# A change to a kernel

A Trainium2 kernel in raw Bass. Each change is traced through the code before it is run; then its result is given, and at the end why.

## The inputs

From the reference program:

~~~python
kernel_name = 'mk_prb_d2_jaxref_r8_d135a6'
~~~

The reference program's inputs, by name, type and shape:

~~~text
L0_attn_x: float32 [4, 512, 128]
L0_attn_Wq: float32 [128, 128]
L0_attn_Wk: float32 [128, 128]
L0_attn_Wv: float32 [128, 128]
L0_attn_Wu: float32 [128, 128]
L0_attn_rel_bias: float32 [511, 8]
L0_ffn_w_gate: float32 [352, 128]
L0_ffn_w_up: float32 [352, 128]
L0_ffn_w_down: float32 [128, 352]
L1_attn_w_cq: float32 [128, 96]
L1_attn_g_qnorm: float32 [96]
L1_attn_w_dq_nope: float32 [96, 512]
L1_attn_w_dq_rope: float32 [96, 1024]
L1_attn_w_ckv: float32 [128, 32]
L1_attn_g_kvnorm: float32 [32]
L1_attn_w_dk_nope: float32 [32, 512]
L1_attn_w_dv: float32 [32, 512]
L1_attn_w_krope: float32 [128, 64]
L1_attn_w_imp: float32 [128, 1]
L1_attn_w_selk: float32 [128, 1536]
L1_attn_w_selv: float32 [128, 512]
L1_attn_w_wink: float32 [128, 1536]
L1_attn_w_winv: float32 [128, 512]
L1_attn_w_gate: float32 [128, 3]
L1_attn_w_proj: float32 [512, 128]
L1_ffn_kernel_router_DE: float32 [128, 8]
L1_ffn_kernel_gating_EDF: float32 [8, 128, 256]
L1_ffn_kernel_up_EDF: float32 [8, 128, 256]
L1_ffn_kernel_down_EFD: float32 [8, 256, 128]
~~~

## The kernel

This version passes the check below. Parts that the changes do not touch are left out, as marked.

~~~python
from contextlib import ExitStack
import concourse.bass as bass
from concourse import mybir
ALU = mybir.AluOpType
ACT = mybir.ActivationFunctionType
F32 = mybir.dt.float32
BF16 = mybir.dt.bfloat16
I32 = mybir.dt.int32
AX_X = mybir.AxisListType.X
P = 128
B, S, D = 4, 512, 128
TT = S // P
# ... lines 13 to 19 left out
QB = 16
PIECES = [(0, [(0, 0, 512)]), (1, [(1, 0, 384), (3, 384, 128)]), (2, [(2, 0, 256)])]
H1, NOPE, ROPE, VH = 16, 32, 64, 32
QK = NOPE + ROPE
QL, KVL, KEEP = 96, 32, 32
SCALE = float(QK) ** -0.5
# ... lines 26 to 33 stand in the diff
MAGIC = 1.5 * 2.0 ** 22
EXP_BITS = 0x7F800000
C_ID, C_UT, C_CM, C_HM, C_LT8, C_IO, C_BM, C_END = 0, 128, 256, 384, 392, 456, 488, 616
class Steps:
    def __init__(self, eng, sem, base):
        self.eng, self.sem, self.base, self.n = eng, sem, base, 0
    def link(self, ins):
        self.n += 1
# ... lines 42 to 63 stand in the diff
    def __init__(self, kinds):
        self.kinds, self.offset, at = kinds, {}, 0
        for part, times in PARTS:
            self.offset[part] = at
# ... lines 68 to 71 left out
    def at(self, b, part, g, k=0):
        n = b * self.batch + self.offset[part] + self.upto(part, k)
        return n + (g - 1) * self.upto(part, None) if part == "middle" else n
ALL_KINDS = ACT_READS | DVE_READS
def program(nc, t):
    with ExitStack() as ctx:
        def sb(name, shape, dt=F32):
            return ctx.enter_context(nc.sbuf_tensor(name, shape, dt))
        def sem(name):
            return ctx.enter_context(nc.semaphore(name))
        bank = [ctx.enter_context(nc.psum_tensor(f"bank{i}", [P, 512], F32)) for i in range(8)]
# ... lines 83 to 95 left out
        ident = cst[:, C_ID:C_ID + P]
# ... lines 97 to 101 left out
        rope = sb("rope", [P, 4, TT, ROPE])
# ... lines 103 to 106 left out
        w0 = sb("w0", [P, 4, D])
# ... lines 108 to 117 left out
        wwin = sb("wwin", [P, H1, QK + VH])
        wproj = sb("wproj", [P, NG, D])
        wexp = [sb(f"wexp{j}", [P, 3, 2 * P]) for j in range(2)]
        xs = sb("xs", [P, TT, D])
# ... lines 122 to 127 stand in the diff
        mv = sb("mv", [P, TT, 2])
        pause = sb("pause", [P, 1])
        rs = [sb(f"rs{i}", [P, TT, 2]) for i in range(5)]
        QN = TT * FF
# ... lines 132 to 134 left out
        hq = sb("hq", [P, QN])
# ... lines 136 to 146 left out
        sbias = carve(0, [P, 3, 512])
        wt0_ = carve(0, [P, 6, 512])
# ... lines 149 to 155 stand in the diff
        gtmp = sb("gtmp", [P, 8])
        scol = sb("scol", [P, TT])
# ... lines 158 to 165 left out
        k_tok = carve(1, [P, TT, GH, QK])
# ... lines 167 to 186 left out
        probT = sb("probT", [P, 4, 512])
        sums = sb("sums", [P, 2, TT, GH])
# ... lines 189 to 195 stand in the diff
        top = sb("top", [P, TT, 8])
        rk = sb("rk", [P, TT, E, E])
        rk2 = sb("rk2", [P, TT, E, E])
        rank8 = sb("rank8", [P, TT, E])
# ... lines 200 to 204 left out
        names = """w_in cst_in x_in ext_in ext_out bias_in out_done ew_in0 ew_in1 ed_in0 ed_in1
            pool_init dve_setup act_setup pe_setup bias_ok bias_masked wq_ready
            ln_var ln_std xn_ready xq_ready tr_ready xnT_ready proj_ready proj_read k0m_ready v0_ready
            gu_ready sg_done h_part hq_ready s0_ready s0_biased w0_done av0_done hqT_tr hqT_ready
            down_done x1_ready cat_ready srow_ready ss_ready rms_var rms_std vs_ready cn_ready kr_ready cT_tr cT_ready
            mean_ready gl_ready gmax_ready gexp_ready lg_ready pexp_ready wdif_ready wexp_ready issel_ready rank_ready
# ... lines 211 to 217 stand in the diff
        FIRST = 4
        STARTED = """exp_done misc_act misc_dve pt_ready pt_done av_done rope_add x1_part dn_ready""".split()
        misc_all, misc_a, misc_d, ropes = (Tally(k) for k in (ALL_KINDS, ACT_READS, DVE_READS, ROPES))
# ... lines 221 to 223 left out
        def _(sp):
            sp.dma_start(cst[:, :], t["consts"]).then_inc(s["cst_in"], 16)
            sp.dma_start(bias_ext[:, 0:RB], t["rel_bias_T"]).then_inc(s["ext_in"], 16)
            sp.dma_start(rope[:, :, :, :], t["rope_table"]).then_inc(s["cst_in"], 16)
# ... lines 228 to 232 left out
            sp.dma_start(hq[:, 768:768 + FF], t["L0_ffn_w_down"]).then_inc(s["cst_in"], 16)
# ... lines 234 to 249 left out
            for dst, src in loads:
                sp.dma_start(dst, src).then_inc(s["w_in"], 16)
# ... lines 252 to 254 left out
            sp.dma_start(ext_dram, bc(rows.rearrange("h (a n) -> h a n", a=1), [H0, P, EXT])).then_inc(s["ext_out"], 16)
# ... lines 256 to 258 left out
            with sp.Fori(0, B) as b:
                with sp.Fori(0, E // 2) as e2:
                    for j in range(2):
                        n = b * E + e2 * 2 + j
                        src = lambda w: t[w][bass.ds(e2 * 2 + j, 1)]
# ... lines 264 to 273 left out
        def _(pool):
# ... lines 275 to 289 left out
            def rope_rows(rows, table, tt, n, b, part, g):
                k = rows.shape[0]
                half = ROPE // 2
                tab = lambda f, lo, hi: bc(rope[0:k, table + f, tt:tt + 1, lo:hi], [k, GH, hi - lo])
# ... lines 294 to 300 left out
            def mix(b, part, g):
                it = b * NG + (NG if part == "end" else g)
                k = [x[1:] for x in STEPS[part]].index(("REP", 1))
                pool.wait_ge(s["misc_dve"], FIRST + misc_d.at(b, part, g, k + 1))
                pool.tensor_tensor(og[:, 0], og[:, 0], og[:, 1], ALU.add).then_inc(s["pool_step"], 1)
                pool.wait_ge(s["pool_step"], it)
                pool.tensor_tensor(og[:, 0], og[:, 0], og2[:, :], ALU.add).then_inc(s["og_ready"], 1)
            def small(b, part, g):
                n = 0
                for k, (_, kind, tt) in enumerate(STEPS[part]):
# ... lines 311 to 313 left out
                    pool.wait_ge(s["misc_act"], FIRST + misc_a.at(b, part, g, k + 1))
# ... lines 315 to 331 left out
        def _(dve):
            def quantise_op(k, st, src, dst, blocks):
                n = blocks * QB
                v = lambda x: x.rearrange("p (k i) -> p k i", i=QB)
                amax, scale, inv = qs[0][:, 0:blocks], qs[1][:, 0:blocks], qs[2][:, 0:blocks]
                spread = lambda x: bc(x.rearrange("p (k a) -> p k a", a=1), [P, blocks, QB])
                y, m = qy[:, 0:n], qm[:, 0:n]
                if k == 0:
                    st.link(dve.tensor_reduce(amax, v(src), AX_X, ALU.max, apply_absolute_value=True))
                elif k == 1:
                    st.link(dve.tensor_scalar(scale, amax, 1.0 / 6.0, 1e-12, ALU.mult, ALU.max))
                    st.link(dve.reciprocal(inv, scale))
                    st.link(dve.tensor_scalar(inv, inv, 1.0 - 2.0 ** -22, None, ALU.mult))
                elif k == 2:
                    st.link(dve.tensor_tensor(v(y), v(src), spread(inv), ALU.mult))
                elif k == 3:
                    st.link(dve.tensor_scalar(m.bitcast(I32), y.bitcast(I32), EXP_BITS, None, ALU.bitwise_and))
                elif k == 4:
                    st.link(dve.tensor_scalar(m, m, 1.0, MAGIC, ALU.max, ALU.mult))
                elif k == 5:
                    st.link(dve.tensor_tensor(y, y, m, ALU.add))
                elif k == 6:
                    st.link(dve.tensor_tensor(y, y, m, ALU.subtract))
                elif k == 7:
                    return dve.tensor_tensor(v(dst), v(y), spread(scale), ALU.mult)
            def quantise(*what):
# ... lines 358 to 372 stand in the diff
                dve.tensor_copy(pause[:, :], ident[:, 0:1])
                for tt in range(TT):
# ... lines 375 to 384 stand in the diff
            dve.wait_ge(s["cst_in"], 16 * 7)
            dve.tensor_copy(ident_b[:, :], ident)
            dve.tensor_copy(mask_b[:, :], cst[:, C_CM:C_CM + P])
            dve.wait_ge(s["ext_out"], 16)
            quantise(st, hq[:, 0:1120], hq[:, 0:1120], 70).then_inc(s["wq_ready"], 1)
            dve.wait_ge(s["w_in"], 16 * W_LOADS[0])
            dve.tensor_copy(wimp_row[:, :], bc(wimp_col[:, :], [P, P])).then_inc(s["wq_ready"], 1)
            dve.wait_ge(s["bias_masked"], 1)
            dve.wait_ge(s["pool_init"], 5)
            def misc(k, b, part, g, gs):
                _, kind, arg = STEPS[part][k]
                if kind not in DVE_READS:
                    return
                ps = bank[6 + k % 2]
                dve.wait_ge(s["misc_ready"], misc_all.at(b, part, g, k + 1))
                if kind == "REP":
                    dve.wait_ge(s["av_copied"], b * NG + (NG if part == "end" else g))
                    dve.tensor_tensor(og[:, arg], ogr[:, arg], ps[:, :], ALU.mult).then_inc(s["misc_dve"], 1)
                elif kind == "S2T":
                    v = ps[:, :].rearrange("p (a n) -> p a n", n=KEEP)
                    gs.link(dve.tensor_reduce(m2[:, 0, :], v, AX_X, ALU.max))
                    xv = x2[:, :].rearrange("p (a n) -> p a n", n=KEEP)
                    dve.tensor_tensor(xv, v, bc(m2[:, 0, :].rearrange("p (a n) -> p a n", n=1), [P, 16, KEEP]),
                                      ALU.subtract).then_inc(s["misc_dve"], 1)
                elif kind == "PROJ":
                    dve.tensor_tensor(x1[:, :, :], ps[:, :].rearrange("p (t n) -> p t n", t=TT), x1[:, :, :],
                                      ALU.add).then_inc(s["misc_dve"], 1)
            def selected(b, part, g, gs):
                it = b * NG + g
                k = [x[1] for x in STEPS[part]].index("SEL")
                dve.wait_ge(s["misc_act"], FIRST + misc_a.at(b, part, g, k + 1))
                dve.tensor_tensor(vs_blk[:, :, :], sel_row[:, :, QK:], blockmask, ALU.mult).then_inc(s["vs_ready"], 1)
                dve.wait_ge(s["p2_ready"], it + 1)
# ... lines 418 to 423 left out
            def weights(it):
                dve.wait_ge(s["exp_done"], FIRST + it * NCH)
                dve.reciprocal(coef[:, :, :, :], sums[:, :, :, :]).then_inc(s["inv_ready"], 1)
            def probs_out(i, it):
                n = it * NCH + i
                dve.wait_ge(s["pt_ready"], FIRST + n + 1)
                dve.wait_ge(s["av_done"], FIRST + it * (NCH // 2) + (i - 4) // 2 + 1)
                i %= NCH
                dve.tensor_copy(probT[:, i % 4, :], bank[2 + i % 2][:, :]).then_inc(s["pt_done"], 1)
            DVE_GROUP = 4
# ... lines 434 to 473 left out
            def group(b, part, g, st=None):
                it = b * NG + g
                gs = Steps(dve, s["dve_group"], it * DVE_GROUP)
                for i in range(NCH):
                    n = it * NCH + i
                    if i == 0 and part != "first":
                        weights(it)
                    dve.wait_ge(s["s_ready"], n + 1)
                    dve.wait_ge(s["exp_done"], FIRST + n - 3)
                    for k, (_, _, c0, w) in enumerate(CHUNKS[PAIR[i][1]]):
                        ins = dve.tensor_reduce(nmax[:, i % 4, k:k + 1], bank[i % 2][:, c0:c0 + w], AX_X, ALU.max, negate=True)
                    ins.then_inc(s["max_ready"], 1)
# ... lines 486 to 495 stand in the diff
                        dve.wait_ge(s["av_done"], FIRST + it * (NCH // 2))
# ... lines 497 to 516 stand in the diff
                ins.then_inc(s["k0m_ready"], 1)
                dve.wait_ge(s["proj_read"], b * 5 + 4)
# ... lines 519 to 544 left out
                st.link(dve.tensor_tensor(x1[:, :, :], b4[3], u0[:, :, :], ALU.mult))
                st.link(dve.tensor_tensor(x1[:, :, :], x1[:, :, :], xs[:, :, :], ALU.add))
# ... lines 547 to 575 stand in the diff
                dve.wait_ge(s["gl_ready"], b + 1)
                st.link(dve.tensor_reduce(gtmp[:, 0:1], bank[3][:, 0:3], AX_X, ALU.max))
# ... lines 578 to 592 left out
                for tt in range(1, TT):
                    ins = dve.tensor_tensor(selbefore[:, tt:tt + 1], selbefore[:, tt - 1:tt], issel[:, tt - 1:tt], ALU.add)
# ... lines 595 to 600 stand in the diff
                    ins = dve.tensor_scalar(onehot[:, tt, :], iota, rank[:, tt:tt + 1], issel[:, tt:tt + 1], ALU.is_equal, ALU.mult)
                ins.then_inc(s["onehot_ready"], 1)
                dve.wait_ge(s["selT_tr"], b + 1)
                dve.tensor_copy(selT[:, :, :], bc(bank[3][:, 64:64 + KEEP].rearrange("p (a k) -> p a k", a=1), [P, GH, KEEP])).then_inc(s["pre_done"], 1)
# ... lines 605 to 608 left out
                group(b, "first", 0, st)
# ... lines 610 to 617 stand in the diff
                        dve.wait_ge(s["esg_done"], 2 * n + f + 1)
                        dve.wait_ge(s["dn_ready"], FIRST + n - 1)
                        dve.tensor_tensor(fuse[:, j, f, :], esg[:, f, :], bank[2 + f][:, :], ALU.mult).then_inc(s["fuse_ready"], 1)
                def add_expert(e, j):
                    n = b * E + e
                    dve.wait_ge(s["dn_ready"], FIRST + n + 1)
                    dve.wait_ge(s["x1_part"], FIRST + n)
                    w = (fw[:, :, e:e + 1] if isinstance(e, int) else fw[:, :, bass.ds(e, 1)])
# ... lines 626 to 639 stand in the diff
            for n in range(3):
                act.wait_ge(s["pe_setup"], n + 1)
                v = bank[n][:, 0:384]
                act.activation(wgu_T[:, n, :] if n < 2 else wd_T[:, :, :].rearrange("p c n -> p (c n)"), v, ACT.Copy).then_inc(s["act_setup"], 1)
            def misc(k, b, part, g):
                _, kind, arg = STEPS[part][k]
                if kind not in ACT_READS:
                    return
                ps = bank[6 + k % 2]
                act.wait_ge(s["misc_ready"], misc_all.at(b, part, g, k + 1))
                if kind == "T":
                    h, which = arg
                    dst = {"q": qT, "k": kT, "w": wT}[which]
                    act.activation(dst[:, h, :], ps[0:QK, :], ACT.Copy).then_inc(s["misc_act"], 1)
                elif kind == "Q":
                    act.activation(q_tok[:, arg], ps[:, 0:GH * QK].rearrange("p (h n) -> p h n", h=GH),
                                   ACT.Copy, scale=SCALE).then_inc(s["misc_act"], 1)
                elif kind == "K":
                    v = ps[:, 0:GH * 64].rearrange("p (h n) -> p h n", h=GH)
                    if part != "start":
                        act.wait_ge(s["v_copied"], b * NG + g + 1)
                    act.activation(k_tok[:, arg, :, 0:NOPE], v[:, :, 0:NOPE], ACT.Copy)
                    act.activation(v_next[:, 0, arg, :].rearrange("p (h n) -> p h n", h=GH), v[:, :, NOPE:], ACT.Copy).then_inc(s["misc_act"], 1)
                elif kind == "W":
# ... lines 664 to 669 stand in the diff
                    act.activation(ksT[:, :, :], ps[0:QK, :].rearrange("p (h k) -> p h k", h=GH)[:, :, 0:KEEP], ACT.Copy).then_inc(s["misc_act"], 1)
                elif kind == "TP2":
                    act.activation(p2T[:, :], ps[:, :], ACT.Copy).then_inc(s["misc_act"], 1)
                elif kind == "S2":
                    act.activation(s2[:, :], ps[:, :], ACT.Copy).then_inc(s["misc_act"], 1)
                elif kind == "AV2":
                    if part in ("middle", "last"):
                        act.wait_ge(s["og_ready"], b * NG + g)
                    act.activation(og2[:, :], ps[:, :], ACT.Copy).then_inc(s["misc_act"], 1)
            def sums_out(it):
                act.wait_ge(s["av_done"], FIRST + it * (NCH // 2))
# ... lines 681 to 683 left out
            def weights(it):
                act.wait_ge(s["inv_ready"], it)
                for a in range(2):
                    ins = act.activation(coef_v[:, a, :, :].rearrange("p t (h v) -> p (t h) v", v=VH),
                                         bc(coef[:, a].rearrange("p t (h a) -> p (t h) a", a=1), [P, TT * GH, VH]),
                                         ACT.Copy, scale=gate[:, 2 * a:2 * a + 1])
                ins.then_inc(s["coef_ready"], 1)
            def group(b, part, g):
                it = b * NG + g
                for i in range(NCH):
# ... lines 694 to 700 left out
                    if i == 1 and part != "first":
# ... lines 702 to 714 stand in the diff
                    for k, x in enumerate(STEPS[part]):
# ... lines 716 to 727 stand in the diff
                    act.activation(dst, src, ACT.Silu).then_inc(s["proj_read"], 1)
# ... lines 729 to 739 left out
                for c in range(3):
                    act.wait_ge(s["hqT_tr"], b * 3 + c + 1)
                    k = 128 if c < 2 else 96
# ... lines 743 to 749 stand in the diff
                    src = bank[tt // 2][:, 256 * (tt % 2):256 * (tt % 2) + CAT]
                    act.activation(square[:, tt, 0:QL], src[:, 0:QL], ACT.Square, accum_out=rs[4][:, tt, 0:1])
                    ins = act.activation(square[:, tt, QL:], src[:, QL:P], ACT.Square, accum_out=rs[4][:, tt, 1:2])
                ins.then_inc(s["ss_ready"], 1)
                act.wait_ge(s["rms_var"], b + 1)
                act.activation(rs[1][:, :, :], rs[0][:, :, :], ACT.Sqrt).then_inc(s["rms_std"], 1)
                act.wait_ge(s["cT_tr"], b + 1)
                act.activation(cT[:, :], bank[7][:, :], ACT.Copy).then_inc(s["cT_ready"], 1)
                for k in range(len(STEPS["start"])):
# ... lines 759 to 773 stand in the diff
                        act.wait_ge(s["eg_ready"], 2 * FIRST + n + 1)
                        act.wait_ge(s["fuse_ready"], 2 * FIRST + n - 1)
                        act.activation(esg[:, f, :], bank[f][:, :], ACT.Silu).then_inc(s["esg_done"], 1)
            act.wait_ge(s["x_in"], 16 * (B + 1))
        @block.tensor
        def _(pe):
            def mm(out, l, r, start=True, stop=True):
                return pe.matmul(out, l, r, start=start, stop=stop, skip_group_check=True)
# ... lines 782 to 794 left out
            def misc(k, b, part, g):
                steps = STEPS[part]
                _, kind, arg = steps[k]
                ps = bank[6 + k % 2]
                free = k if k < 2 else k - 1
                pe.wait_ge(s["misc_act"], FIRST + misc_a.at(b, part, g, free))
                pe.wait_ge(s["misc_dve"], FIRST + misc_d.at(b, part, g, free))
# ... lines 802 to 811 left out
                elif kind == "T":
                    h, which = arg
                    last = max([j for j, x in enumerate(steps[:k]) if x[1] == {"q": "Q", "k": "K", "w": "W"}[which]], default=-1)
                    pe.wait_ge(s["misc_act"], FIRST + misc_a.at(b, part, g, last + 1))
                    pe.wait_ge(s["rope_add"], FIRST + ropes.at(b, part, g, last + 1))
                    if part == "start" and which == "k":
                        pe.wait_ge(s["kr_ready"], b + 1)
# ... lines 819 to 824 stand in the diff
                elif kind == "TKS":
                    pe.wait_ge(s["misc_act"], FIRST + misc_a.at(b, part, g, k))
                    pe.wait_ge(s["rope_add"], FIRST + ropes.at(b, part, g, k))
                    for h in range(GH):
                        ins = pe.transpose(ps[0:QK, h * P:(h + 1) * P], sel_row[:, h, 0:QK], ident)
                elif kind == "S2":
                    pe.wait_ge(s["misc_act"], FIRST + misc_a.at(b, part, g, k))
                    for h in range(GH):
                        ins = mm(ps[h * KEEP:(h + 1) * KEEP, :], ksT[:, h, :], qT[:, h, :])
                elif kind == "S2T":
                    pe.wait_ge(s["misc_act"], FIRST + misc_a.at(b, part, g, k))
                    for tt in range(TT):
                        ins = pe.transpose(ps[:, tt * P:(tt + 1) * P], s2[:, tt * P:(tt + 1) * P], ident)
                elif kind == "TP2":
                    pe.wait_ge(s["p2_scaled"], b * NG + g + 1)
                    for tt in range(TT):
                        ins = pe.transpose(ps[:, tt * P:(tt + 1) * P], x2[:, tt * P:(tt + 1) * P], ident)
                elif kind == "AV2":
                    pe.wait_ge(s["misc_act"], FIRST + misc_a.at(b, part, g, k))
                    pe.wait_ge(s["vs_ready"], b * NG + g + 1)
                    ins = mm(ps[:, :], vs_blk[:, :, :].rearrange("p h v -> p (h v)"), p2T[:, :])
                elif kind == "REP":
                    pe.wait_ge(s["coef_ready"], b * NG + (NG if part == "end" else g))
                    for tt in range(TT):
                        ins = mm(ps[:, tt * P:(tt + 1) * P], coef_v[:, arg, tt, :], ident)
                elif kind == "PROJ":
                    pe.wait_ge(s["og_ready"], b * NG + (NG if part == "end" else g))
# ... lines 852 to 855 left out
            def probs_T(i, n):
                pe.wait_ge(s["exp_done"], FIRST + n)
                pe.wait_ge(s["pt_done"], FIRST + n - 2)
                for k in range(4):
                    ins = pe.transpose(bank[2 + i % 2][:, k * P:(k + 1) * P], prob[:, i % 2, k * P:(k + 1) * P], ident)
                ins.then_inc(s["pt_ready"], 1)
            def values(i, it):
                pe.wait_ge(s["pt_done"], FIRST + it * NCH + i + 2)
                i %= NCH
                for a, q, c0, w in CHUNKS[PAIR[i][1]]:
                    for k in range(w // P):
                        for j in range(2):
                            h = PAIR[i + j][0]
                            ins = mm(bank[4 + a][h * VH:(h + 1) * VH, q * P:(q + 1) * P], v_now[:, a, k, h * VH:(h + 1) * VH],
                                     probT[:, (i + j) % 4, c0 + k * P:c0 + (k + 1) * P], k == 0, k == w // P - 1)
                ins.then_inc(s["av_done"], 1)
            def group(b, part, g):
# ... lines 873 to 882 stand in the diff
                    for a, q, c0, w in CHUNKS[PAIR[i][1]]:
                        keys = (kT, wT)[a]
                        mm(bank[i % 2][:, c0:c0 + w], qT[:, h, q * P:(q + 1) * P], keys[:, h, 0:w], True, False)
# ... lines 886 to 889 left out
                    if i % 2 and (i >= 3 or part != "first"):
                        if i == 3:
                            pe.wait_ge(s["v_copied"], it + 1)
                            if part != "first":
                                pe.wait_ge(s["av_copied"], it)
                        values(i - 3, it)
# ... lines 896 to 925 stand in the diff
                        pe.wait_ge(s["h_part"], b * TT + tt - 1)
                    mm(bank[5 + tt % 2][:, 0:FF], xqT[:, tt * P:(tt + 1) * P], wgu_T[:, 0, 0:FF])
                    mm(bank[7 if tt % 2 else 2][:, 0:FF], xqT[:, tt * P:(tt + 1) * P], wgu_T[:, 1, 0:FF]).then_inc(s["gu_ready"], 1)
# ... lines 929 to 957 left out
                for tt in range(TT):
                    for c in range(3):
                        k = 128 if c < 2 else 96
                        ins = mm(bank[2][:, tt * P:(tt + 1) * P], hqT[0:k, c, tt * P:(tt + 1) * P], wd_T[0:k, c, :], c == 0, c == 2)
                ins.then_inc(s["down_done"], 1)
                pe.wait_ge(s["xn_ready"], b * 2 + 2)
# ... lines 964 to 970 stand in the diff
                mm(bank[2][:, :], wimp_row[:, :], xnT[:, :]).then_inc(s["srow_ready"], 1)
                pe.wait_ge(s["mean_ready"], b + 1)
                mm(bank[3][:, 0:3], mean_rep[:, :], wgate[:, :]).then_inc(s["gl_ready"], 1)
                pe.wait_ge(s["cn_ready"], b + 1)
                for tt in range(TT):
# ... lines 976 to 982 stand in the diff
                mm(bank[3][:, 8:8 + TT], ones[:, :], selbefore[:, :], False, True).then_inc(s["rank_ready"], 1)
                pe.wait_ge(s["onehot_ready"], b + 1)
# ... lines 985 to 996 stand in the diff
                    for f in range(2):
                        pe.wait_ge(s["fuse_ready"], 2 * FIRST + 2 * n + f - 1)
                        mm(bank[f][:, :], wexp[j][:, 0, f * P:(f + 1) * P], xnT[:, :])
                        mm(bank[2 + f][:, :], wexp[j][:, 1, f * P:(f + 1) * P], xnT[:, :]).then_inc(s["eg_ready"], 1)
                def down(e, j):
                    n = b * E + e
                    pe.wait_ge(s[f"ed_in{j}"], (n - j) * 8 + 16)
                    pe.wait_ge(s["fuse_ready"], 2 * FIRST + 2 * n + 2)
                    pe.wait_ge(s["x1_part"], FIRST + n - 1)
                    for tt in range(TT):
                        for f in range(2):
# ... lines 1008 to 1021 stand in the diff
        "L1_attn_g_kvnorm", "L1_attn_w_dk_nope", "L1_attn_w_dv", "L1_attn_w_krope", "L1_attn_w_imp", "L1_attn_w_selk",
# ... lines 1023 to 1061 left out
~~~

## The check

Each version is built for the chip and then run in the instruction-level simulator with its race detector on. The run must end, and the outputs must be finite and agree with the reference within bounds. A version can fail by a data race, a semaphore race, a deadlock, NaN or inf, wrong values, a read of memory that it has not written, or a refusal by the build. The simulator fills memory that was never written with NaN and refuses most reads of bytes that still belong to an earlier tile.

## Change 1, to the kernel above

~~~diff
--- before.py
+++ after.py
@@ -26,8 +26,8 @@
 GH = 4
 NG = H1 // GH
 CAT = QL + KVL + ROPE + 8
-CHUNKS = [[(0, 3, 0, 512)], [(1, 3, 0, 512)],
-          [(0, 2, 0, 384), (0, 0, 384, 128)], [(1, 2, 0, 384), (1, 0, 384, 128)],
+CHUNKS = [[(0, 3, 0, 512)], [(0, 2, 0, 384), (0, 0, 384, 128)],
+          [(1, 3, 0, 512)], [(1, 2, 0, 384), (1, 0, 384, 128)],
           [(0, 1, 0, 256), (1, 1, 256, 256)]]
 NCH = len(CHUNKS) * GH
 E, EF = 8, 256
@@ -42,22 +42,23 @@
         ins.then_inc(self.sem, 1)
         self.eng.wait_ge(self.sem, self.base + self.n)
 PAIR = [(2 * (i // (2 * len(CHUNKS))) + i % 2, i // 2 % len(CHUNKS)) for i in range(NCH)]
-OWN = [(0, "SEL", 0), (0, "T", (2, "q")), (1, "T", (2, "k")), (2, "T", (3, "q")), (2, "T", (2, "w")), (3, "T", (3, "k")),
-       (3, "T", (3, "w")), (4, "TKS", 0), (5, "S2", 0), (7, "S2T", 0), (10, "TP2", 0), (12, "AV2", 0)]
-AHEAD = [(5, "Q", 0), (6, "Q", 1), (7, "Q", 2), (8, "Q", 3), (9, "W", 0), (10, "W", 1), (11, "W", 2), (12, "W", 3),
-         (13, "K", 0), (13, "K", 1), (14, "K", 2), (14, "K", 3),
-         (15, "T", (0, "q")), (15, "T", (1, "q")), (16, "T", (0, "w")), (16, "T", (1, "w")), (17, "T", (0, "k")), (17, "T", (1, "k"))]
-BEFORE = [(4, "REP", 0), (6, "REP", 1), (11, "PROJ", 0)]
+OWN = [(0, "SEL", 0), (0, "T", (2, "q")), (1, "T", (2, "k")), (1, "T", (0, "w")), (2, "T", (1, "w")), (3, "T", (3, "q")),
+       (3, "T", (2, "w")), (4, "T", (3, "k")), (4, "T", (3, "w")), (5, "TKS", 0), (6, "S2", 0), (8, "S2T", 0), (11, "TP2", 0), (14, "AV2", 0)]
+AHEAD = [(7, "Q", 0), (8, "Q", 1), (9, "Q", 2), (10, "Q", 3), (11, "W", 0), (12, "W", 1), (13, "W", 2), (14, "W", 3),
+         (15, "K", 0), (15, "K", 1), (16, "K", 2), (16, "K", 3),
+         (17, "T", (0, "q")), (17, "T", (1, "q")), (18, "T", (0, "k")), (18, "T", (1, "k"))]
+BEFORE = [(5, "REP", 0), (7, "REP", 1), (12, "PROJ", 0)]
+NEXT_ROW = [(12, "XN", 0), (18, "XQ", 0)]
 STEPS = {
-    "start": ([(0, k, tt) for k in "QKW" for tt in range(TT)]
-              + [(0, "T", (h, k)) for k in "qkw" for h in range(2)]),
+    "start": ([(0, k, tt) for k in "QWK" for tt in range(TT)]
+              + [(0, "T", (h, k)) for k in "qk" for h in range(2)]),
     "first": sorted(OWN + AHEAD, key=lambda x: x[0]),
     "middle": sorted(BEFORE + OWN + AHEAD, key=lambda x: x[0]),
-    "last": sorted(BEFORE + OWN, key=lambda x: x[0]),
+    "last": sorted(BEFORE + OWN + NEXT_ROW, key=lambda x: x[0]),
     "end": [(NCH, "REP", 0), (NCH, "REP", 1), (NCH, "PROJ", 0)],
 }
 PARTS = [("start", 1), ("first", 1), ("middle", NG - 2), ("last", 1), ("end", 1)]
-ACT_READS = {"T", "Q", "K", "W", "SEL", "TKS", "TP2", "AV2", "S2"}
+ACT_READS = {"T", "Q", "K", "W", "SEL", "TKS", "TP2", "AV2", "S2", "XN", "XQ"}
 DVE_READS = {"S2T", "REP", "PROJ"}
 ROPES = {"Q", "W", "SEL"}
 class Tally:
@@ -122,6 +123,7 @@
         x1 = sb("x1", [P, TT, D])
         xn = sb("xn", [P, TT, D])
         xnT = sb("xnT", [P, S])
+        xn0T = sb("xn0T", [P, S])
         xq = sb("xq", [P, TT * D])
         xqT = sb("xqT", [P, S])
         stat = sb("stat", [P, TT, 6])
@@ -149,7 +151,7 @@
         wt0 = lambda h, j, a, z: wt0_[:, h * 3 + j, a:z]
         cn = sb("cn", [P, TT, P])
         cT = sb("cT", [P, S])
-        kr = sb("kr", [P, 3, ROPE])
+        kr = sb("kr", [P, 3, 2, ROPE])
         mean_col = sb("mean_col", [P, 2])
         mean_rep = sb("mean_rep", [P, P])
         gate = sb("gate", [P, 3])
@@ -189,7 +191,7 @@
         coef = sb("coef", [P, 2, TT, GH])
         coef_v = qy[:, 0:2 * TT * P].rearrange("p (a t n) -> p a t n", a=2, t=TT)
         ogr = qm[:, 0:2 * S].rearrange("p (a n) -> p a n", a=2)
-        s2 = sb("s2", [P, S])
+        s2 = hq[:, 0:S]
         og = sb("og", [P, 2, S])
         lg = sb("lg", [P, TT, E])
         pr = sb("pr", [P, TT, E])
@@ -211,7 +213,7 @@
             onehot_ready selT_tr pre_done misc_ready misc_act misc_dve rope_mul rope_add
             v_copied s_ready max_ready exp_done pt_ready pt_done av_done p2_ready c2_ready
             av_copied og_ready p2_scaled inv_ready coef_ready eg_ready esg_done fuse_ready dn_ready
-            dve_step dve_group x1_part pool_step""".split()
+            dve_step dve_front dve_group x1_part pool_step""".split()
         s = {n: sem(n) for n in names}
         def bc(ap, shape):
             return ap.broadcast_to(shape)
@@ -358,15 +360,15 @@
                 for k in range(8):
                     ins = quantise_op(k, *what)
                 return ins
-            def inv_sqrt(st, var, n, b, which, ready, std):
+            def inv_sqrt(st, n, count, std):
                 k = lambda i: rs[i][:, :, 0:n]
-                dve.wait_ge(s[std], which)
+                dve.wait_ge(s[std], count)
                 st.link(dve.reciprocal(k(2), k(1)))
                 st.link(dve.tensor_tensor(k(3), k(2), k(2), ALU.mult))
                 st.link(dve.tensor_tensor(k(3), k(3), k(0), ALU.mult))
                 st.link(dve.tensor_scalar(k(3), k(3), -0.5, 1.5, ALU.mult, ALU.add))
                 st.link(dve.tensor_tensor(k(4), k(2), k(3), ALU.mult))
-            def layernorm(st, src, b, which):
+            def ln_variance(st, src):
                 for tt in range(TT):
                     ins = dve.bn_stats(stat[:, tt, :], src[:, tt, :])
                 st.link(ins)
@@ -375,10 +377,24 @@
                     ins = dve.bn_aggr(mv[:, tt, :], stat[:, tt, :])
                 st.link(ins)
                 dve.tensor_scalar(rs[0][:, :, 0:1], mv[:, :, 1:2], LN_EPS, None, ALU.add).then_inc(s["ln_var"], 1)
-                inv_sqrt(st, rs[0], 1, b, b * 2 + which, "ln_var", "ln_std")
+            def ln_rows(st, src, n):
+                inv_sqrt(st, 1, n, "ln_std")
                 for tt in range(TT):
                     ins = dve.tensor_scalar(xn[:, tt, :], src[:, tt, :], mv[:, tt, 0:1], rs[4][:, tt, 0:1], ALU.subtract, ALU.mult)
                 ins.then_inc(s["xn_ready"], 1)
+            DVE_FRONT = 16
+            def front(i, n, st):
+                if i == 5:
+                    dve.wait_ge(s["x_in"], n * 16 + 16)
+                    ln_variance(st, xs)
+                if i == 9:
+                    ln_rows(st, xs, 2 * n + 1)
+                if 10 <= i < 18:
+                    if i == 10:
+                        dve.wait_ge(s["xn_ready"], 2 * n + 1)
+                    ins = quantise_op(i - 10, st, xn[:, :, :].rearrange("p t d -> p (t d)"), xq[:, :], S // QB)
+                    if i == 17:
+                        ins.then_inc(s["xq_ready"], 1)
             st = Steps(dve, s["dve_setup"], 0)
             dve.wait_ge(s["ext_in"], 16)
             dve.tensor_copy(bias_ext[:, RB:], bc(bias_ext[:, RB - 1:RB], [H0, 1024 - RB])).then_inc(s["bias_ok"], 1)
@@ -486,10 +502,12 @@
                     for k, x in enumerate(STEPS[part]):
                         if x[0] == i:
                             misc(k, b, part, g, gs)
-                    if i == 8:
+                    if i == 9:
                         selected(b, part, g, gs)
                     if part == "first":
                         router(i, b, st)
+                    if part == "last":
+                        front(i, b + 1, st)
                     if i > 0 or part != "first":
                         probs_out(i - 1, it)
                     if i == 1:
@@ -497,20 +515,13 @@
                         dve.wait_ge(s["misc_act"], FIRST + misc_a.at(b, part, g))
                         dve.tensor_copy(v_now[:, :, :, :], v_next[:, :, :, :]).then_inc(s["v_copied"], 1)
                 return gs
-            def end(b):
-                it = b * NG + NG
-                gs = Steps(dve, s["dve_group"], it * DVE_GROUP)
-                probs_out(-1, it)
-                weights(it)
-                for k in range(len(STEPS["end"])):
-                    misc(k, b, "end", None, gs)
-            DVE_STEPS = 96
+            fr = Steps(dve, s["dve_front"], 0)
+            for i in range(NCH):
+                front(i, 0, fr)
+            assert fr.n == DVE_FRONT, fr.n
+            DVE_STEPS = 76
             with dve.Fori(0, B) as b:
                 st = Steps(dve, s["dve_step"], b * DVE_STEPS)
-                dve.wait_ge(s["x_in"], b * 16 + 16)
-                layernorm(st, xs, b, 1)
-                dve.wait_ge(s["xn_ready"], b * 2 + 1)
-                quantise(st, xn[:, :, :].rearrange("p t d -> p (t d)"), xq[:, :], S // QB).then_inc(s["xq_ready"], 1)
                 dve.wait_ge(s["proj_read"], b * 5 + 2)
                 for h in range(H0):
                     ins = dve.tensor_scalar(k0m[:, h, :], k0T[:, :], headmask[:, h:h + 1], None, ALU.mult)
@@ -547,29 +558,21 @@
                 dve.wait_ge(s["down_done"], b + 1)
                 dve.tensor_tensor(x1[:, :, :], x1[:, :, :], b4[2], ALU.add).then_inc(s["x1_ready"], 1)
                 dve.wait_ge(s["x1_ready"], b + 1)
-                layernorm(st, x1, b, 2)
-                dve.wait_ge(s["xnT_ready"], b * 3 + 3)
+                ln_variance(st, x1)
+                ln_rows(st, x1, b * 2 + 2)
+                dve.wait_ge(s["xnT_ready"], b + 3)
                 st.link(dve.tensor_reduce(mean_col[:, 0:1], xnT[:, :], AX_X, ALU.add))
                 st.link(dve.tensor_scalar(mean_col[:, 1:2], mean_col[:, 0:1], 1.0 / S, None, ALU.mult))
                 dve.tensor_copy(mean_rep[:, :], bc(mean_col[:, 1:2], [P, P])).then_inc(s["mean_ready"], 1)
                 dve.wait_ge(s["ss_ready"], b + 1)
                 dve.tensor_scalar(rs[0][:, :, 0:1], rs[4][:, :, 0:1], 1.0 / QL, RMS_EPS, ALU.mult, ALU.add)
                 dve.tensor_scalar(rs[0][:, :, 1:2], rs[4][:, :, 1:2], 1.0 / KVL, RMS_EPS, ALU.mult, ALU.add).then_inc(s["rms_var"], 1)
-                inv_sqrt(st, rs[0], 2, b, b + 1, "rms_var", "rms_std")
+                inv_sqrt(st, 2, b + 1, "rms_std")
                 cat = lambda tt: bank[tt // 2][:, 256 * (tt % 2):256 * (tt % 2) + CAT]
                 for tt in range(TT):
                     dve.scalar_tensor_tensor(cn[:, tt, 0:QL], cat(tt)[:, 0:QL], rs[4][:, tt, 0:1], gnorm[:, 0:QL], ALU.mult, ALU.mult)
                     ins = dve.scalar_tensor_tensor(cn[:, tt, QL:], cat(tt)[:, QL:P], rs[4][:, tt, 1:2], gnorm[:, QL:], ALU.mult, ALU.mult)
                 ins.then_inc(s["cn_ready"], 1)
-                half = ROPE // 2
-                for tt in range(TT):
-                    src = cat(tt)[:, P:P + ROPE]
-                    dve.scalar_tensor_tensor(kr[:, 0, :], src, 1.0 / H1, rope[:, 2, tt, :], ALU.mult, ALU.mult)
-                    dve.scalar_tensor_tensor(kr[:, 1, 0:half], src[:, half:], 1.0 / H1, rope[:, 3, tt, 0:half], ALU.mult, ALU.mult)
-                    st.link(dve.scalar_tensor_tensor(kr[:, 1, half:], src[:, 0:half], 1.0 / H1, rope[:, 3, tt, half:], ALU.mult, ALU.mult))
-                    st.link(dve.tensor_tensor(kr[:, 2, :], kr[:, 0, :], kr[:, 1, :], ALU.add))
-                    ins = dve.tensor_copy(k_tok[:, tt, :, NOPE:], bc(kr[:, 2:3, :], [P, GH, ROPE]))
-                ins.then_inc(s["kr_ready"], 1)
                 for tt in range(TT):
                     ins = dve.tensor_copy(lg[:, tt, :], cat(tt)[:, P + ROPE:])
                 st.link(ins)
@@ -595,6 +598,17 @@
                     if tt < TT - 1:
                         st.link(ins)
                 ins.then_inc(s["issel_ready"], 1)
+                half = ROPE // 2
+                for k in range(2):
+                    src = bank[k][:, :].rearrange("p (t n) -> p t n", t=2)[:, :, P:P + ROPE]
+                    tab = rope[:, :, 2 * k:2 * k + 2, :]
+                    dve.scalar_tensor_tensor(kr[:, 0], src, 1.0 / H1, tab[:, 2], ALU.mult, ALU.mult)
+                    dve.scalar_tensor_tensor(kr[:, 1, :, 0:half], src[:, :, half:], 1.0 / H1, tab[:, 3, :, 0:half], ALU.mult, ALU.mult)
+                    st.link(dve.scalar_tensor_tensor(kr[:, 1, :, half:], src[:, :, 0:half], 1.0 / H1, tab[:, 3, :, half:], ALU.mult, ALU.mult))
+                    st.link(dve.tensor_tensor(kr[:, 2], kr[:, 0], kr[:, 1], ALU.add))
+                    for tt in range(2):
+                        ins = dve.tensor_copy(k_tok[:, 2 * k + tt, :, NOPE:], bc(kr[:, 2, tt:tt + 1, :], [P, GH, ROPE]))
+                ins.then_inc(s["kr_ready"], 1)
                 dve.wait_ge(s["rank_ready"], b + 1)
                 st.link(dve.tensor_copy(rank[:, :], bank[3][:, 8:8 + TT]))
                 for tt in range(TT):
@@ -610,8 +624,7 @@
                 assert st.n == DVE_STEPS, st.n
                 with dve.Fori(1, NG - 1) as g:
                     group(b, "middle", g)
-                group(b, "last", NG - 1)
-                end(b)
+                group(b, "last", NG - 1, Steps(dve, s["dve_front"], b * DVE_FRONT + DVE_FRONT))
                 def fuses(e, j):
                     n = b * E + e
                     for f in range(2):
@@ -626,14 +639,22 @@
                     for tt in range(TT):
                         ins = dve.scalar_tensor_tensor(x1[:, tt, :], b4[4 + j][:, tt, :], w[:, tt, :], x1[:, tt, :], ALU.mult, ALU.add)
                     ins.then_inc(s["x1_part"], 1)
+                it = b * NG + NG
+                gs = Steps(dve, s["dve_group"], it * DVE_GROUP)
+                probs_out(-1, it)
+                weights(it)
                 fuses(0, 0)
-                with dve.Fori(0, E // 2 - 1) as e2:
+                misc(0, b, "end", None, gs)
+                misc(1, b, "end", None, gs)
+                fuses(1, 1)
+                misc(2, b, "end", None, gs)
+                dve.wait_ge(s["misc_dve"], FIRST + misc_d.at(b, "end", None, 3))
+                add_expert(0, 0)
+                with dve.Fori(1, E // 2) as e2:
+                    fuses(e2 * 2, 0)
+                    add_expert(e2 * 2 - 1, 1)
                     fuses(e2 * 2 + 1, 1)
                     add_expert(e2 * 2, 0)
-                    fuses(e2 * 2 + 2, 0)
-                    add_expert(e2 * 2 + 1, 1)
-                fuses(E - 1, 1)
-                add_expert(E - 2, 0)
                 add_expert(E - 1, 1)
         @block.scalar
         def _(act):
@@ -664,6 +685,10 @@
                     v = ps[:, :].rearrange("p (h n) -> p h n", h=GH)
                     act.activation(w_tok[:, arg], v[:, :, 0:QK], ACT.Copy)
                     act.activation(v_next[:, 1, arg, :].rearrange("p (h n) -> p h n", h=GH), v[:, :, QK:], ACT.Copy).then_inc(s["misc_act"], 1)
+                elif kind == "XN":
+                    act.activation(xn0T[:, :], ps[:, :], ACT.Copy).then_inc(s["misc_act"], 1)
+                elif kind == "XQ":
+                    act.activation(xqT[:, :], ps[:, :], ACT.Copy).then_inc(s["misc_act"], 1)
                 elif kind == "SEL":
                     act.activation(sel_row[:, :, :], ps[:, :].rearrange("p (h n) -> p h n", h=GH), ACT.Copy).then_inc(s["misc_act"], 1)
                 elif kind == "TKS":
@@ -702,13 +727,16 @@
                         sums_out(it)
                     if i == 2 and part != "first":
                         weights(it)
+                    if i == 6 and part == "last":
+                        act.wait_ge(s["ln_var"], b * 2 + 3)
+                        act.activation(rs[1][:, :, 0:1], rs[0][:, :, 0:1], ACT.Sqrt).then_inc(s["ln_std"], 1)
                     if i == 7 and part == "first":
                         act.wait_ge(s["lg_ready"], b + 1)
                         act.activation(pr[:, :, :], lg[:, :, :], ACT.Exp).then_inc(s["pexp_ready"], 1)
                     if i == 11 and part == "first":
                         act.wait_ge(s["wdif_ready"], b + 1)
                         act.activation(tw[2][:, :], tw[1][:, :], ACT.Exp).then_inc(s["wexp_ready"], 1)
-                    if i == 7:
+                    if i == 8:
                         k = [x[1] for x in STEPS[part]].index("S2T")
                         act.wait_ge(s["misc_dve"], FIRST + misc_d.at(b, part, g, k + 1))
                         act.activation(p2[:, :], x2[:, :], ACT.Exp).then_inc(s["p2_ready"], 1)
@@ -716,12 +744,12 @@
                         if x[0] == i:
                             misc(k, b, part, g)
             act.dma_start(xs[:, :, :], t["L0_attn_x"][0].rearrange("(t p) d -> p t d", p=P)).then_inc(s["x_in"], 16)
+            act.wait_ge(s["ln_var"], 1)
+            act.activation(rs[1][:, :, 0:1], rs[0][:, :, 0:1], ACT.Sqrt).then_inc(s["ln_std"], 1)
+            for n, dst in enumerate((xn0T, xqT)):
+                act.wait_ge(s["tr_ready"], n + 1)
+                act.activation(dst[:, :], bank[6 + n][:, :], ACT.Copy).then_inc(s["xnT_ready"], 1)
             with act.Fori(0, B) as b:
-                act.wait_ge(s["ln_var"], b * 2 + 1)
-                act.activation(rs[1][:, :, 0:1], rs[0][:, :, 0:1], ACT.Sqrt).then_inc(s["ln_std"], 1)
-                for n, dst in enumerate((xnT, xqT)):
-                    act.wait_ge(s["tr_ready"], b * 3 + n + 1)
-                    act.activation(dst[:, :], bank[6 + n][:, :], ACT.Copy).then_inc(s["xnT_ready"], 1)
                 for n, dst in enumerate((q0T[:, :], k0T[:, :], k0[:, :, :], v0[:, :, :], u0[:, :, :])):
                     act.wait_ge(s["proj_ready"], b * 5 + n + 1)
                     src = bank[n][:, :] if n < 2 else b4[n]
@@ -743,7 +771,7 @@
                     act.activation(hqT[0:k, c, :], bank[5 + c][0:k, :], ACT.Copy).then_inc(s["hqT_ready"], 1)
                 act.wait_ge(s["ln_var"], b * 2 + 2)
                 act.activation(rs[1][:, :, 0:1], rs[0][:, :, 0:1], ACT.Sqrt).then_inc(s["ln_std"], 1)
-                act.wait_ge(s["tr_ready"], b * 3 + 3)
+                act.wait_ge(s["tr_ready"], b + 3)
                 act.activation(xnT[:, :], bank[6][:, :], ACT.Copy).then_inc(s["xnT_ready"], 1)
                 act.wait_ge(s["cat_ready"], b + 1)
                 for tt in range(TT):
@@ -759,15 +787,13 @@
                     misc(k, b, "start", None)
                 act.wait_ge(s["gmax_ready"], b + 1)
                 act.activation(gtmp[:, 4:7], gtmp[:, 1:4], ACT.Exp).then_inc(s["gexp_ready"], 1)
+                act.dma_start(xs[:, :, :], t["x_next"][bass.ds(b, 1)].rearrange("a (t p) d -> p (a t) d", p=P)).then_inc(s["x_in"], 16)
                 group(b, "first", 0)
                 with act.Fori(1, NG - 1) as g:
                     group(b, "middle", g)
                 group(b, "last", NG - 1)
                 sums_out(b * NG + NG)
                 weights(b * NG + NG)
-                for k in range(len(STEPS["end"])):
-                    misc(k, b, "end", None)
-                act.dma_start(xs[:, :, :], t["x_next"][bass.ds(b, 1)].rearrange("a (t p) d -> p (a t) d", p=P)).then_inc(s["x_in"], 16)
                 with act.Fori(0, E) as e:
                     for f in range(2):
                         n = (b * E + e) * 2 + f
@@ -819,6 +845,10 @@
                     src = {"q": q_tok, "k": k_tok, "w": w_tok}[which]
                     for tt in range(TT):
                         ins = pe.transpose(ps[0:QK, tt * P:(tt + 1) * P], src[:, tt, h, :], ident)
+                elif kind in ("XN", "XQ"):
+                    pe.wait_ge(s["xn_ready" if kind == "XN" else "xq_ready"], b * 2 + 3 if kind == "XN" else b + 2)
+                    for tt in range(TT):
+                        ins = pe.transpose(ps[:, tt * P:(tt + 1) * P], xn[:, tt, :] if kind == "XN" else xq[:, tt * P:(tt + 1) * P], ident)
                 elif kind == "SEL":
                     ins = mm(ps[:, :], selT[:, :, :].rearrange("p a k -> p (a k)"),
                              wsel[:, bass.ds(g * GH, GH), :].rearrange("p h n -> p (h n)"))
@@ -873,10 +903,13 @@
                 steps = STEPS[part]
                 it = b * NG + g
                 own = max(k for k, x in enumerate(steps) if x[1] == "T" and x[2][0] >= 2) + 1
+                ws = [x[1:] for x in steps].index(("T", (1, "w"))) + 1
                 pe.wait_ge(s["misc_act"], FIRST + misc_a.at(b, part, g))
                 for i in range(NCH):
                     n = it * NCH + i
                     h = PAIR[i][0]
+                    if i == 4:
+                        pe.wait_ge(s["misc_act"], FIRST + misc_a.at(b, part, g, ws))
                     if i == NCH // 2:
                         pe.wait_ge(s["misc_act"], FIRST + misc_a.at(b, part, g, own))
                     pe.wait_ge(s["exp_done"], FIRST + n - 1)
@@ -896,30 +929,25 @@
                     for k, x in enumerate(steps):
                         if x[0] == i:
                             misc(k, b, part, g)
-            def end(b):
-                it = b * NG + NG
-                probs_T(NCH - 1, it * NCH)
-                values(-2, it)
-                for k in range(len(STEPS["end"])):
-                    misc(k, b, "end", None)
+            pe.wait_ge(s["xn_ready"], 1)
+            for tt in range(TT):
+                ins = pe.transpose(bank[6][:, tt * P:(tt + 1) * P], xn[:, tt, :], ident)
+            ins.then_inc(s["tr_ready"], 1)
+            pe.wait_ge(s["xq_ready"], 1)
+            for tt in range(TT):
+                ins = pe.transpose(bank[7][:, tt * P:(tt + 1) * P], xq[:, tt * P:(tt + 1) * P], ident)
+            ins.then_inc(s["tr_ready"], 1)
+            pe.wait_ge(s["xnT_ready"], 2)
             with pe.Fori(0, B) as b:
-                pe.wait_ge(s["xn_ready"], b * 2 + 1)
-                pe.wait_ge(s["misc_dve"], FIRST + misc_d.at(b, "start", None))
-                for tt in range(TT):
-                    ins = pe.transpose(bank[6][:, tt * P:(tt + 1) * P], xn[:, tt, :], ident)
-                ins.then_inc(s["tr_ready"], 1)
-                pe.wait_ge(s["xq_ready"], b + 1)
-                for tt in range(TT):
-                    ins = pe.transpose(bank[7][:, tt * P:(tt + 1) * P], xq[:, tt * P:(tt + 1) * P], ident)
-                ins.then_inc(s["tr_ready"], 1)
-                pe.wait_ge(s["xnT_ready"], b * 3 + 1)
+                pe.wait_ge(s["misc_act"], FIRST + misc_a.at(b, "start", None))
+                pe.wait_ge(s["x1_part"], FIRST + b * E - 1)
                 for n in range(2):
-                    mm(bank[n][:, :], w0[:, n, :], xnT[:, :]).then_inc(s["proj_ready"], 1)
+                    mm(bank[n][:, :], w0[:, n, :], xn0T[:, :]).then_inc(s["proj_ready"], 1)
                 for n, w in ((2, 1), (3, 2), (4, 3)):
                     for tt in range(TT):
-                        ins = mm(bank[n][:, tt * P:(tt + 1) * P], xnT[:, tt * P:(tt + 1) * P], w0[:, w, :])
+                        ins = mm(bank[n][:, tt * P:(tt + 1) * P], xn0T[:, tt * P:(tt + 1) * P], w0[:, w, :])
                     ins.then_inc(s["proj_ready"], 1)
-                pe.wait_ge(s["xnT_ready"], b * 3 + 2)
+                pe.wait_ge(s["x1_part"], FIRST + b * E)
                 pe.wait_ge(s["proj_read"], b * 5 + 3)
                 for tt in range(TT):
                     if tt >= 2:
@@ -964,7 +992,7 @@
                 for tt in range(TT):
                     ins = pe.transpose(bank[6][:, tt * P:(tt + 1) * P], xn[:, tt, :], ident)
                 ins.then_inc(s["tr_ready"], 1)
-                pe.wait_ge(s["xnT_ready"], b * 3 + 3)
+                pe.wait_ge(s["xnT_ready"], b + 3)
                 for tt in range(TT):
                     ins = mm(bank[tt // 2][:, 256 * (tt % 2):256 * (tt % 2) + CAT], xnT[:, tt * P:(tt + 1) * P], wcat[:, :])
                 ins.then_inc(s["cat_ready"], 1)
@@ -976,7 +1004,8 @@
                     ins = pe.transpose(bank[7][:, tt * P:(tt + 1) * P], cn[:, tt, :], ident)
                 ins.then_inc(s["cT_tr"], 1)
                 pe.wait_ge(s["cT_ready"], b + 1)
-                for k in range(len(STEPS["start"])):
+                start = len(STEPS["start"])
+                for k in range(start - 4):
                     misc(k, b, "start", None)
                 pe.wait_ge(s["issel_ready"], b + 1)
                 mm(bank[3][:, 8:8 + TT], utri, issel[:, :], True, False)
@@ -985,12 +1014,13 @@
                 for tt in range(TT):
                     ins = mm(bank[3][:, 64:64 + KEEP], xn[:, tt, :], onehot[:, tt, :], tt == 0, tt == TT - 1)
                 ins.then_inc(s["selT_tr"], 1)
+                for k in range(start - 4, start):
+                    misc(k, b, "start", None)
                 pe.wait_ge(s["pre_done"], b + 1)
                 group(b, "first", 0)
                 with pe.Fori(1, NG - 1) as g:
                     group(b, "middle", g)
                 group(b, "last", NG - 1)
-                end(b)
                 def gate_up(e, j):
                     n = b * E + e
                     pe.wait_ge(s[f"ew_in{j}"], (n - j) * 16 + 32)
@@ -1008,14 +1038,20 @@
                             ins = mm(bank[4 + j][:, tt * P:(tt + 1) * P], fuse[:, j, f, tt * P:(tt + 1) * P],
                                      wexp[j][:, 2, f * P:(f + 1) * P], f == 0, f == 1)
                     ins.then_inc(s["dn_ready"], 1)
+                it = b * NG + NG
+                probs_T(NCH - 1, it * NCH)
+                values(-2, it)
                 gate_up(0, 0)
-                with pe.Fori(0, E // 2 - 1) as e2:
+                misc(0, b, "end", None)
+                misc(1, b, "end", None)
+                gate_up(1, 1)
+                misc(2, b, "end", None)
+                down(0, 0)
+                with pe.Fori(1, E // 2) as e2:
+                    gate_up(e2 * 2, 0)
+                    down(e2 * 2 - 1, 1)
                     gate_up(e2 * 2 + 1, 1)
                     down(e2 * 2, 0)
-                    gate_up(e2 * 2 + 2, 0)
-                    down(e2 * 2 + 1, 1)
-                gate_up(E - 1, 1)
-                down(E - 2, 0)
                 down(E - 1, 1)
 _INS = ["L0_attn_x", "L0_attn_Wq", "L0_attn_Wk", "L0_attn_Wv", "L0_attn_Wu", "L0_ffn_w_gate", "L0_ffn_w_up",
         "L0_ffn_w_down", "L1_attn_w_cq", "L1_attn_g_qnorm", "L1_attn_w_dq_nope", "L1_attn_w_dq_rope", "L1_attn_w_ckv",
~~~

### Trace

1. Hunks in order.
   - CHUNKS: chunks 1 and 2 swap.
   - STEPS: T(0,w) and T(1,w) move into OWN; the misc slots shift; XN/XQ join "last"; "start" becomes Q, W, K and then four T.
   - Buffers: new `xn0T`; `kr` becomes [P,3,2,64]; `s2` becomes a view of `hq`.
   - New semaphore `dve_front`.
   - DVE: layernorm is split, and `front` runs in a prologue and in "last"; `selected` moves to i=9; `kr` moves behind `issel_ready`; `end` is interleaved with the experts.
   - ACT: XN/XQ reads, Sqrt at i=6, `p2` at i=8, an earlier `xs` DMA.
   - PE: XN/XQ, a `ws` wait, new prologue transposes, new waits before the projections, a split "start", a new expert order.

2. Do the step counts agree? `ln_variance` links 2, `inv_sqrt` 5, quantise 1+3+1+1+1+1+1 = 9. The sum is 16, equal to `DVE_FRONT`. The row loses 7+9 = 16, and `kr` goes from 8 links to 4, so 96-16-4 = 76 matches `DVE_STEPS`. Row b's front base is 16b+16, behind the prologue's 16.

3. Layernorm counters. `xn_ready`: prologue 1, second norm 2b+2, front 2b+3. PE's XN waits `b*2+3`. ACT waits `ln_var` 2b+3 at i=6, and DVE increments it at i=5; `ln_rows` at i=9 waits `ln_std` 2(b+1)+1. `xq_ready` reaches b+2 at i=17 and XQ is at 18. `tr_ready` and `xnT_ready` are 2 after the prologue, then b+3. `x_in`: n=b+1 needs 16(b+2), and row 3 needs 80 = 16(B+1). All agree.

4. Can the earlier `xs` DMA overwrite rows still read? DVE's last read is `x1 + xs`, before its gate reduction. ACT issues the DMA after `gmax_ready` b+1, whose data come from that reduction. DVE's later front read waits `x_in`. Ordered.

5. `front` uses `qy` and `qm`, which are also `coef_v` and `ogr`. In "last", REP 1 is at i=7; DVE waits its `misc_ready`, so PE has read `coef_v`, and DVE itself reads `ogr` then. Quantise first writes `qy` at i=12 (k=2) and `qm` at i=13. For `ogr`, ACT's `sums_out` follows `av_done` for the whole group, hence `pt_done` from DVE after i=17. ACT writes `coef_v` only after `inv_ready`, which DVE gives after `probs_out(-1)`. Closed.

6. wT. PAIR gives i=4,5 chunk 2, the first to use `wT`, for heads 0 and 1. T(0,w) is at i=1 and T(1,w) at i=2; PE waits `ws` at i=4, ACT copies at i=1,2, with no back dependency. Heads 2 and 3 are read from i=10, after the `own` wait covering T(3,w) at 4. The source `w_tok` is overwritten from i=11. `k_tok` is overwritten from 15, after T(3,k) at 4; `q_tok` from 7, after T(3,q) at 3. `kT` heads 0,1 are replaced at 18, after their reads at i<10; `qT` at 17, after S2 at 6. With no earlier W in the part, `last` is -1 and the T waits cover every copy and rope of the earlier parts.

7. Chain in a middle group: REP0 5, TKS 5, S2 6, REP1 7, S2T 8, `p2` on ACT at 8, `selected` on DVE at 9, TP2 11, PROJ 12, AV2 14. ACT at i=8 waits S2T from DVE's i=8; PE's S2T waits ACT steps only up to Q0 at i=7. DVE at 9 waits `p2_ready` from ACT's 8. No cycle. Pool's place for `mix` is left out; REP1 still precedes PROJ by five slots.

8. The split "start". PE does 12 steps, waits `issel_ready`, then does the four T. ACT runs all 16 steps before its `gmax_ready` wait and gate Exp. Is there a cycle? If DVE waited `gexp_ready` before `issel_ready`, ACT would wait for PE, PE for DVE and DVE for ACT. That wait lies in left-out lines, either 578-592 or later (605-608, or the router). The printed lines do not place it; nothing printed before `issel_ready` needs the exponent. This stays open as a risk.

9. `kr`: `kr[:, 0]` is [P,2,64], `src` is [P,2,64], `tab[:, 2]` is [P,2,64]; halves match. Banks 0 and 1 stay live until `pre_done`, since group "first" waits for it. `kr[:, 2]` is rewritten at k=1 behind a linked instruction that follows the copies. PE's T(k) waits `kr_ready`. One PSUM input and one SBUF input per operation is legal.

10. End and experts. `values(-2)` waits `pt_done` for every copy, so `gate_up(0,0)` may write banks 2 and 3; `probs_T` waited every exp, freeing 0 and 1. `fuses(0,0)` needs ACT's Silu, which follows `weights`, which follows DVE's `weights(it)`; no cycle. REP0, REP1 and PROJ use banks 6, 7, 6. PROJ waits `og_ready`, behind REP and `av_copied`, so `down(0,0)` may take bank 4. `fuses(1,1)` waits `dn_ready` FIRST+8b, already met; `gate_up(1,1)` needs the fuses of expert 0, which DVE issues before. The loop e2=1..3 covers `gate_up` and `fuses` of experts 2 to 7. The `misc_dve` wait orders `x1` before `add_expert(0,0)`.

11. Row turn. PE waits `x1_part` FIRST+8b-1 (expert 6 read from bank 4) before banks 0-4; `down(7)` had waited for all fuses. Bank 5 waits FIRST+8b, which also follows DVE's PROJ read of bank 6. `misc_act` at row start covers XN and XQ, so `xn0T` and `xqT` are ready. The experts read `xnT`, which is not touched until after the next projections.

12. `s2` on `hq`: ACT writes it at i=6; `hq` was transposed long before, and the next row's `hq` writes follow PE's S2T read at i=8. Other views of `hq` may sit in left-out lines. The space change is `xn0T` +2048, `s2` -2048, `kr` +768 bytes; the total cannot be formed.

13. `values` with swapped chunks: each (a, q, head) finishes its k chain before another chain starts in that bank and quadrant, and the two j heads lie in different 32-partition quadrants. The Trainium skill's page on PSUM says that groups in different quadrants are independent, so `start` flags do no harm.

14. Forecast. No printed fault was found. The riskiest new access is `front` quantising into `qy`/`qm` over `coef_v`/`ogr`, closed for PE's read of `coef_v` by DVE's `misc_ready` wait of REP 1 at i=7. The remaining doubt is a deadlock through the unseen `gexp_ready` wait, then a race on an unseen view of `hq`. A pass is the likelier result.

Verdict before the run: it passes the check (chance of passing: 75 in 100).

### Result

The version passed the check.

## Why change 1 passed

A near version failed with a data race:

~~~text
RaceCondition: Single-core race (core 0)
READ(x1) without proper synchronization with prior op WRITE(x1) which is DVE instruction #512, but this READ is only synchronized with DVE instructions through #509.
Prior Instruction I-2151 : DVE TensorTensor wait:S[misc_ready]>=R[DVE_tmp_2148] out=[dt.float32@x1_set:[[512, 128], [1, 512]]] in=[dt.float32@bank6_set:[[512, 128], [1, 512]], dt.float32@x1_set:[[512, 128], [1, 512]]] op=AluOpType.add  update:S[misc_dve]++1
[cut]
~~~

From that version to this one:

~~~diff
--- before.py
+++ after.py
@@ -649,4 +649,5 @@
                 fuses(1, 1)
                 misc(2, b, "end", None, gs)
+                dve.wait_ge(s["misc_dve"], FIRST + misc_d.at(b, "end", None, 3))
                 add_expert(0, 0)
                 with dve.Fori(1, E // 2) as e2:
~~~

The weakest place is `x1` at the row's end. PROJ writes it on DVE, and `add_expert(0, 0)` reads and rewrites it on DVE. The near version lacked `dve.wait_ge(s["misc_dve"], FIRST + misc_d.at(b, "end", None, 3))`; the message names the PROJ add, DVE #512, as the unsynchronized write, with the reader ordered only through #509.

In the earlier kernel, `fuses(0,0)` stood after PROJ. `down(0,0)` waits for its `fuse_ready`, and `add_expert` waits for `dn_ready`, so a later DVE completion vouched for PROJ. Now `fuses(0, 0)` and `fuses(1, 1)` both precede PROJ, so neither `fuse_ready` nor `dn_ready` says anything about it. The `x1_part` wait, at `FIRST + n`, concerns earlier experts only.

"end" holds REP, REP, PROJ, three `misc_dve` increments, so a count of 3 names PROJ itself.

The deciding rule is that issue order on DVE does not make a same-engine read after a write safe. The message shows the checker enforcing it, and the Trainium skill's VectorE page states that the pipeline drain does not make such a read safe and that a semaphore does. Whether this particular pair would read stale data on a chip is not run.

The trace in hindsight. The forecast was right. Step 10 decided it: it named the `misc_dve` wait as ordering `x1` before `add_expert(0,0)`, in one sentence, without saying that the moved fuses had removed the older protection. Step 14 ranked `qy`/`qm` as the riskiest access instead. Step 8 rested on the left-out `gexp_ready` wait, and steps 5, 7 and 12 touched left-out lines (the `ogr` writer, Pool's place for `mix`, other views of `hq`). The pass settles for the simulator that no deadlock or reported race arises there.

To carry over. When instructions are moved across a same-engine write, check whether a later read was ordered only because a semaphore came from an instruction issued after that write, and whether an explicit wait on the write's own increment replaces it.
